# A change to a kernel

A Trainium2 kernel in raw Bass. Each change is traced through the code before it is run; then its result is given, and at the end why.

## The inputs

The reference program's inputs, by name, type and shape:

~~~text
x: float32 [8, 256, 128]
ctx_1024: float32 [8, 1601, 128]
L0_xattn_Wq: float32 [128, 1024]
L0_xattn_Wk: float32 [128, 1024]
L0_xattn_Wv: float32 [128, 1024]
L0_xattn_Wo: float32 [1024, 128]
L0_ffn_gate_weight: float32 [8, 128]
L0_ffn_W1: float32 [8, 128, 512]
L0_ffn_b1: float32 [8, 512]
L0_ffn_W2: float32 [8, 512, 128]
L0_ffn_b2: float32 [8, 128]
L0_ffn_Ws1: float32 [128, 512]
L0_ffn_bs1: float32 [512]
L0_ffn_Ws2: float32 [512, 128]
L0_ffn_bs2: float32 [128]
L1_xattn_Wq: float32 [128, 128]
L1_xattn_bq: float32 [128]
L1_xattn_Wk: float32 [128, 128]
L1_xattn_bk: float32 [128]
L1_xattn_Wv: float32 [128, 128]
L1_xattn_bv: float32 [128]
L1_xattn_Wr: float32 [128, 128]
L1_xattn_br: float32 [128]
L1_ffn_base_W: float32 [128, 128]
L1_ffn_base_b: float32 [128]
L1_ffn_shared_A: float32 [16, 128]
L1_ffn_shared_B: float32 [128, 16]
L1_ffn_routed_A: float32 [6, 16, 128]
L1_ffn_routed_B: float32 [6, 128, 16]
L1_ffn_router_W: float32 [6, 128]
L1_ffn_router_b: float32 [6]
~~~

## The kernel

This version passes the check below. Parts that the changes do not touch are left out, as marked.

~~~python
import concourse.bass as bass
from concourse import mybir
from contextlib import ExitStack
import math
F32 = mybir.dt.float32
F32R = mybir.dt.float32r
BF16 = mybir.dt.bfloat16
U32 = mybir.dt.uint32
ACT = mybir.ActivationFunctionType
ALU = mybir.AluOpType
AX = mybir.AxisListType
P = 128
B, S, D = 8, 256, 128
N = 1601
H, HD = 16, 64
NC = -(-N // P)
LAST = N - (NC - 1) * P
TILES = B * S // P
# ... lines 19 to 22 left out
def f32(ap):
    return ap.bitcast(F32)
# ... lines 25 to 59 left out
class MoeTensors:
    def __init__(self, nc, es, E, F):
        def sb(name, shape, dt=F32):
            return es.enter_context(nc.sbuf_tensor("m_" + name, shape, dt))
        FC = F // P
        self.ROWS = FC * (E + 1) + (E + 1) + E
        self.K = [sb("K_hi", [P, 2, NC * P], F32R), sb("K_lo", [P, 2, NC * P], F32R)]
        self.xT = [k[:, :, :].rearrange("p a n -> p (a n)")[:, 0:B * S] for k in self.K]
        self.W1 = [sb("W1_hi0", [P, F], F32R), sb("W1_lo0", [P, F], F32R)]
        self.W2 = [sb("W2_hi0", [P, F], F32R), sb("W2_lo0", [P, F], F32R)]
        self.smallT = sb("smallT", [P, self.ROWS])
# ... lines 71 to 76 stand in the diff
            return es.enter_context(nc.sbuf_tensor("f_" + name, shape, dt))
        ER = E * RK
# ... lines 79 to 82 left out
        self.xT = sb("xT", [P, B * S])
# ... lines 84 to 91 left out
def attention_0(nc, x, ctx_in, wq, wk, wv, wo, moe_small, ws1, ws2, M, XS, ident):
    GROUPS = 4
    PAIRS = H // 2 // GROUPS
    STEPS = NC
    STAGES = GROUPS * B
    PIECES = [(0, 402), (402, 400), (802, 400), (1202, 400)]
    K_PIECES = PIECES[:3] + [(1202, NC * P - 1202)]
# ... lines 99 to 117 left out
        return 0 if kind in ("pv", "recip", "shift", "scan", "xn", "stat", "aggr", "rstd", "scale") else 1
# ... lines 119 to 127 left out
        first, middle, last = [[[] for _ in range(STEPS)] for _ in range(3)]
# ... lines 129 to 198 left out
        return sum(uses(kind) for slot in slots for _, kind, _ in slot)
# ... lines 200 to 205 left out
    def numbered(slots, use):
        out = []
        for slot in slots:
            row = []
            for s, kind, i in slot:
                row.append((s, kind, i, use if uses(kind) else None))
                use += uses(kind)
            out.append(row)
        return out
# ... lines 215 to 218 left out
    with ExitStack() as es:
        def sb(name, shape, dt=F32):
            return es.enter_context(nc.sbuf_tensor("a_" + name, shape, dt))
        def sem(name):
            return es.enter_context(nc.semaphore("a_" + name))
        c_nat = sb("c_nat", [P, NC, D])
        cT = [[sb(f"cT_{part}{i}", [P, NC * P], F32R) for part in ("hi", "lo")] for i in range(2)]
# ... lines 226 to 231 left out
        Wq = [sb("Wq_hi", [P, H * HD], F32R), sb("Wq_lo", [P, H * HD], F32R)]
# ... lines 233 to 266 left out
        Sc = es.enter_context(nc.psum_tensor("a_scores", [P, 2, PAIRS * S], F32))
        PV = es.enter_context(nc.psum_tensor("a_pv", [P, 2, PAIRS * S], F32))
        X = es.enter_context(nc.psum_tensor("a_work", [P, BANKS, 512], F32))
        x_loaded, rest_loaded, c_loaded = sem("x_loaded"), sem("rest_loaded"), sem("c_loaded")
# ... lines 271 to 279 left out
        consts, pick_ready = sem("consts"), sem("pick_ready")
# ... lines 281 to 354 left out
            def body(it, c):
                b = c // GROUPS + 1
                if c % GROUPS == 0 and (it is not None or 0 < b < B) and c > 0:
                    taken(sp, it, items_of(plan(proj_plan(c - 1)), c - 1, ("proj",))[0])
                    load_residual(at(it, 2, b), b % 2)
                if c % GROUPS == 2 and (it is not None or b + 1 < B):
                    taken(sp, it, items_of(plan(c), b, ("cxT",))[0])
                    sp.nop(nofuse=True)
                    sp.wait_ge(col_done, at(it, 4, 2 * b + 2))
                    load_context(at(it, 2, b + 1))
# ... lines 365 to 377 left out
            def link(ins):
                chain[0] += 1
                ins.then_inc(pool_chain, 1)
                pool.wait_ge(pool_chain, chain[0])
# ... lines 382 to 441 left out
        def _(pe):
            def split_product(out, a, b, cols_a, cols_b):
                nc.tensor.matmul(out, a[0][:, cols_a], b[0][:, cols_b], start=True, stop=False)
                nc.tensor.matmul(out, a[0][:, cols_a], b[1][:, cols_b], start=False, stop=False)
                return nc.tensor.matmul(out, a[1][:, cols_a], b[0][:, cols_b], start=False, stop=True)
# ... lines 447 to 464 left out
            def item(it, s, kind, i, use):
# ... lines 466 to 521 left out
                elif kind == "ml":
                    all_taken(pe, None, items_of(plan(STAGES - 1), STAGES, ("mT",))[0:i + 1])
                    taken(pe, None, items_of(plan(STAGES - 1), STAGES, ("mw",))[0])
                    E = M.gwT[0].shape[1]
# ... lines 526 to 565 left out
            def body(it, c):
                for j, slot in enumerate(plan(c)):
                    if j + 1 < STEPS:
                        scores(it, c, j + 1)
                    elif has_next(it, c):
                        scores(it, c + 1, 0)
                    for s, kind, i, use in slot:
                        if kind == "pv":
                            pv(it, *previous(c, j))
                            pv(it, c, j)
                        elif use is not None:
                            item(it, s, kind, i, use)
# ... lines 578 to 648 left out
            def exp(it, c, j):
                act.wait_ge(scores_done, steps_of(it, c, j + 1))
                if j == 0 and c % GROUPS == 0:
                    act.wait_ge(col_done, at(it, 4, 2 * (c // GROUPS) + 2))
                if c > 0 or j >= 4:
                    act.wait_ge(pv_done, steps_of(it, c, j - 3))
                    added = c * (STEPS - 1) + max(j - 4, 1) if j >= 4 else (c - 1) * (STEPS - 1) + j + STEPS - 4
                    act.wait_ge(den_added, at(it, (STEPS - 1) * TURN, added))
                nc.scalar.activation(probs[:, buffer(c, j), :].rearrange("p (o n) -> p o n", o=2), Sc[:, :, :], ACT.Exp,
                                     bias=mask_col[:, c // GROUPS % 2, j:j + 1]).then_inc(probs_done, 1)
# ... lines 659 to 686 left out
        def _(dve):
            chain = [0]
            def link(ins):
                chain[0] += 1
                ins.then_inc(dve_chain, 1)
                dve.wait_ge(dve_chain, chain[0])
# ... lines 693 to 720 left out
            def item(it, s, kind, i, use):
# ... lines 722 to 820 left out
                elif kind == "ml":
                    n = len(m_tiles(i))
                    E = M.gwT[0].shape[1]
# ... lines 824 to 826 left out
            def body(it, c):
                for j, slot in enumerate(plan(c)):
                    if c == 0 and j == STD_STEP + 2:
                        dve.wait_ge(rest_std, 1)
                        nc.vector.reciprocal(stats[:, 1, REST], stats[:, 1, REST]).then_inc(rest_std, 1)
                    if c == 0 and j == STEPS - 1:
                        dve.wait_ge(xn_all, 1)
                    for s, kind, i, use in slot:
                        item(it, s, kind, i, use)
            for s, kind, i, use in prologue_items():
                item(None, s, kind, i, use)
            stages(dve, body)
# ... lines 839 to 845 stand in the diff
    FC = F // P
# ... lines 847 to 851 left out
    LATE = slice(TILES - 2, TILES)
    NORMED, LOGITS = 3, 5
    ROUND_AT = [10 + 3 * r for r in range(ROUNDS)]
# ... lines 855 to 860 stand in the diff
        def sem(name):
            return es.enter_context(nc.semaphore("m_" + name))
# ... lines 863 to 865 left out
        xT, smallT, gwT, logits, bit_steps = M.xT, M.smallT, M.gwT, M.logits, M.bit_steps
# ... lines 867 to 882 left out
        before = sb("before", [P, P], BF16)
# ... lines 884 to 896 left out
        Y = es.enter_context(nc.psum_tensor("m_y", [P, 2, 512], F32))
        R = es.enter_context(nc.psum_tensor("m_route", [P, 2, 512], F32))
        found = R[:, 1, 300:301].bitcast(U32)
        threshold = sb("threshold", [P, 1])
        w_loaded = [sem("w_loaded0"), sem("w_loaded1")]
        consts = sem("consts")
        dve_chain = sem("dve_chain")
        var_ready, std_ready, xn_ready = sem("var_ready"), sem("std_ready"), sem("xn_ready")
        xT_filled, xT_hi_done, xT_done = sem("xT_filled"), sem("xT_hi_done"), sem("xT_done")
# ... lines 906 to 911 left out
        w_split = sem("w_split")
# ... lines 913 to 926 stand in the diff
            if it is not None or c * STEPS + k >= 4:
# ... lines 928 to 932 left out
        def _(sp):
            def load_weights(c, up, down):
                sp.dma_start(w1_raw[:, c % 2, :], up).then_inc(w_loaded[c % 2], 16)
                sp.dma_start(w2_raw[:, c % 2, :].rearrange("p (k d) -> p k d", d=D),
                             down.rearrange("(k p) d -> p k d", p=P)).then_inc(w_loaded[c % 2], 16)
# ... lines 938 to 947 left out
            def body(it, c):
                e = at(it, 2, c)
                if it is not None or c > 1:
                    sp.wait_ge(w_split, at(it, 8, 4 * c - 4))
                    load_weights(c + 1, w1[e, :, :], w2[e, :, :])
                if it is not None or c > 1:
                    sp.wait_ge(y_taken, at(it, 2 * TG, c * TG))
                if it is None and c == 2:
                    sp.wait_ge(raw_scaled, TG)
# ... lines 957 to 971 stand in the diff
                raw, W = ((w1_raw, W1), (w2_raw, W2))[n]
                if n == 0:
                    pool.wait_ge(w_loaded[c % 2], at(it, 32, 32 * ((c + 1) // 2)))
# ... lines 975 to 979 left out
                nc.gpsimd.tensor_tensor(W[c % 2][1][:, :], raw[:, c % 2, :], f32(W[c % 2][0][:, :]),
                                        ALU.subtract).then_inc(w_split, 1)
            def body(it, c):
# ... lines 983 to 988 left out
                if it is None and c == 2:
                    for tg in range(TG):
# ... lines 991 to 1002 stand in the diff
        @block.tensor
        def _(pe):
            def late_transposes():
# ... lines 1006 to 1008 left out
                last.then_inc(xT_filled, 1)
            def late_logits():
                pe.wait_ge(xT_done, 1)
                for t in range(2):
                    out, cols = R[:, 0, t * E:(t + 1) * E], slice((TILES - 2 + t) * P, (TILES - 1 + t) * P)
# ... lines 1014 to 1028 left out
            def down(it, c, k):
# ... lines 1030 to 1033 left out
                out, W, cols = Y[:, tg % 2, :], W2[c % 2], slice(fc * P, (fc + 1) * P)
# ... lines 1035 to 1038 left out
            def body(it, c):
                for k in range(STEPS):
                    up(it, c, k)
                    if it is None and c < 2:
                        routing(2 * (c * STEPS + k))
                    if k >= LAG:
                        down(it, c, k - LAG)
                    elif c > 0:
# ... lines 1047 to 1052 stand in the diff
                if g == LOGITS:
                    late_logits()
                if g in ROUND_AT:
                    pe.wait_ge(counted, 3 * (ROUND_AT.index(g) + 1))
                    nc.tensor.matmul(R[:, 1, 0:3], ones_b[:, :], above[:, :], start=True, stop=True)\
                      .then_inc(summed, 1)
                if g == TIES:
                    pe.wait_ge(ties_ready, 2)
                    nc.tensor.matmul(R[:, 0, 0:1], ones_b[:, :], n_greater[:, :], start=True, stop=True)
                    nc.tensor.matmul(R[:, 0, P:2 * P], ones_b[:, :], equal[:, :], start=True, stop=True)
                    nc.tensor.matmul(R[:, 0, 2 * P:3 * P], before[:, :], equal[:, :], start=True,
                                     stop=True).then_inc(ties_summed, 1)
# ... lines 1065 to 1071 stand in the diff
            pe.wait_ge(added, E * TG)
# ... lines 1073 to 1078 left out
        def _(act):
            act.wait_ge(var_ready, 1)
            nc.scalar.activation(stats[:, :, 1], stats[:, :, 1], ACT.Sqrt).then_inc(std_ready, 1)
            act.wait_ge(xT_filled, 1)
            nc.scalar.activation(xT[0][:, (TILES - 2) * P:T], R[:, 1, 0:2 * P], ACT.Copy).then_inc(xT_hi_done, 1)
# ... lines 1084 to 1100 left out
        def _(dve):
            chain = [0]
            def link(ins):
                chain[0] += 1
                ins.then_inc(dve_chain, 1)
                dve.wait_ge(dve_chain, chain[0])
# ... lines 1107 to 1113 left out
            for t in range(2):
                nc.vector.tensor_scalar(xn[:, t, :], XS[:, TILES - 2 + t, :], stats[:, t, 0:1], stats[:, t, 1:2],
                                        ALU.subtract, ALU.mult).then_inc(xn_ready, 1)
            dve.wait_ge(xT_hi_done, 1)
# ... lines 1118 to 1123 left out
            nc.vector.tensor_tensor(logits[:, :, :], logits[:, :, :], bc(top[:, 0, :], E), ALU.subtract).then_inc(centred, 1)
            dve.wait_ge(exped, 1)
            link(nc.vector.tensor_reduce(top[:, 1, :], logits[:, :, :], AX.X, ALU.add))
            link(nc.vector.reciprocal(top[:, 1, :], top[:, 1, :]))
# ... lines 1128 to 1134 stand in the diff
                for j in range(3):
                    nc.vector.tensor_scalar(junk[:, j, :], flat, f32(candidates[:, j:j + 1]), None, ALU.is_ge, ALU.add,
# ... lines 1137 to 1195 left out
            def body(it, c):
                for k in range(STEPS):
# ... lines 1198 to 1200 left out
                    if it is None and c == 2 and k in RAW_AT:
                        tg = RAW_AT.index(k)
# ... lines 1203 to 1205 left out
                        nc.vector.tensor_tensor(raw_y[:, tg, :], raw_y[:, tg, :], gate_rows[:, 1, tg * 512:(tg + 1) * 512],
                                                ALU.mult).then_inc(raw_scaled, 1)
# ... lines 1208 to 1211 left out
                    if k % FC == FC - 1:
                        if k >= FC:
                            take_y(it, c, k // FC - 1)
                        elif c > 0:
# ... lines 1216 to 1221 stand in the diff
                dve.wait_ge(accT_filled, g + 1)
# ... lines 1223 to 1236 stand in the diff
        return 2 * (c > 0) + 8 * (c + 1 < STAGES) + 8 * (c + 2 < STAGES) + EARLY // 4 * (c + 1 == STAGES)
    def numbered(items, use):
        out = []
        for c, kind, i in items:
            takes = kind in ("cT", "angle", "max", "den", "proj", "fT")
# ... lines 1242 to 1253 stand in the diff
        slots = [[] for _ in range(SLOTS)]
# ... lines 1255 to 1274 left out
        use, out = first_use(c), []
        for slot in slots:
            row = [(kind, i, use) for _, kind, i, use in numbered([(c, kind, i) for kind, i in slot], use)]
# ... lines 1278 to 1280 left out
    with ExitStack() as es:
        def sb(name, shape, dt=F32):
            return es.enter_context(nc.sbuf_tensor("b_" + name, shape, dt))
        def sem(name):
            return es.enter_context(nc.semaphore("b_" + name))
        xn = sb("xn", [P, TILES, D])
        parts = sb("parts", [P, TILES, 6])
# ... lines 1288 to 1306 stand in the diff
        maxes = sb("maxes", [P, 2, 8])
# ... lines 1308 to 1314 left out
        ones_b = sb("ones_b", [P, P], BF16)
# ... lines 1316 to 1334 stand in the diff
        den_added, norm_done = sem("den_added"), sem("norm_done")
# ... lines 1336 to 1339 left out
        def filled(eng, it, use):
            eng.wait_ge(bank_full[use % 2], at(it, TURN // 2, use // 2 + 1))
        def taken(eng, it, use):
            eng.wait_ge(bank_free[use % 2], at(it, TURN // 2, use // 2 + 1))
# ... lines 1344 to 1360 left out
        def rows_of(j, k):
            return LAST if 2 * j + k == NC - 1 else P
        def chunks_of(j):
# ... lines 1364 to 1375 stand in the diff
                sp.dma_start(dst[0:LAST, NC - 1, :], ctx_in[b, (NC - 1) * P:N, :]).then_inc(loaded, 16)
# ... lines 1377 to 1385 stand in the diff
                if angles:
                    load_for_transposes(it, c + 2)
                if c > 0 and maxima:
                    sp.wait_ge(pv_done, step_of(it, c, 0))
                    load(c_nat[:, (c + 1) % 2, :, :], at(it, 2, c + 1), c_loaded[(c + 1) % 2])
            stages(sp, body)
            for dst, src in ffn_loads:
# ... lines 1393 to 1399 stand in the diff
                s, (off, w) = prep_of(c, "k_hi"), PIECES[i]
                pool.wait_ge(k_hi_done, at(it, 8, 4 * s + i + 1))
                nc.gpsimd.tensor_tensor(K[s % 2][1][:, off:off + w], cosT[:, i, :w],
                                        f32(K[s % 2][0][:, off:off + w]), ALU.subtract).then_inc(k_lo_done, 1)
            def body(it, c):
                slots = the_plan(it, c)
                for j in range(STEPS):
                    if 0 < j < STEPS - 1:
                        add_probs(it, c, j)
                    for kind, i, use in slots[2 * j] + slots[2 * j + 1]:
                        if kind == "k_hi":
                            k_low(it, c, i)
            def add_probs(it, c, j):
# ... lines 1413 to 1420 left out
                nc.gpsimd.tensor_tensor(den[:, :], first, probs[:, j % 4, :], ALU.add).then_inc(den_added, 1)
            for c, kind, i, use in PROLOGUE:
                if kind == "k_hi":
                    k_low(None, c, i)
# ... lines 1425 to 1454 stand in the diff
                    taken(pe, it, use - 2)
                out = X[:, bank, :]
                if kind == "cT":
                    pe.wait_ge(c_in_loaded, at(it, 64, 32 * (s + 1)))
# ... lines 1459 to 1461 left out
                elif kind == "angle":
                    off, w = PIECES[i]
                    last = split_product(out[:, :w], Wkr, cT, slice(0, D), slice(off, off + w))
                elif kind == "max":
                    off, w = PIECES[i % 4]
# ... lines 1467 to 1520 left out
            def body(it, c):
                tail, maxima, angles = flags(it, c)
                slots = the_plan(it, c)
                for j in range(STEPS):
                    for k in range(2):
# ... lines 1526 to 1529 left out
                            qk(it, c + 1, j + 2 - STEPS, k)
# ... lines 1531 to 1557 stand in the diff
                    filled(act, it, use)
                    w = min(4, NC - 4 * i) * P
                    nc.scalar.activation(cT[0][:, i * 512:i * 512 + w], X[:, use % 2, :w], ACT.Copy)\
                      .then_inc(c_hi_done, 1)
                elif kind == "cos":
                    w = PIECES[i][1]
                    act.wait_ge(angle_steps, at(it, 24, 12 * s + 3 * i + 3))
# ... lines 1565 to 1580 left out
            def exp(it, c, j):
# ... lines 1582 to 1590 left out
                rows, cols = rows_of(j, 0) if chunks_of(j) == 1 else P, chunks_of(j) * S
                nc.scalar.activation(probs[0:rows, j % 4, 0:cols], Sc[0:rows, j % 4, 0:cols], ACT.Exp)\
                  .then_inc(probs_done, 1)
            def body(it, c):
                tail, maxima, angles = flags(it, c)
                slots = the_plan(it, c)
                for j in range(STEPS):
                    if j + 1 < STEPS:
                        exp(it, c, j + 1)
                    elif maxima:
                        exp(it, c + 1, 0)
# ... lines 1602 to 1610 stand in the diff
            chain = [0]
            def link(ins):
                chain[0] += 1
# ... lines 1614 to 1636 stand in the diff
                dve.wait_ge(qs_ready, at(it, 4, 2 * s + 1))
                nc.vector.tensor_tensor(Qs[s % 2][1][:, :], rows, f32(Qs[s % 2][0][:, :]), ALU.subtract)\
                  .then_inc(qs_ready, 1)
            def item(it, c, kind, i, use):
# ... lines 1641 to 1644 left out
                elif kind == "cT":
                    w = min(4, NC - 4 * i) * P
                    cols = slice(i * 512, i * 512 + w)
# ... lines 1648 to 1710 left out
                elif kind == "fscale":
                    for t in range(4 * i, 4 * i + 4):
                        nc.vector.tensor_scalar(FT.xn[:, t, :], XS[:, t, :], FT.stats[:, t, 0:1], FT.stats[:, t, 1:2],
                                                ALU.subtract, ALU.mult).then_inc(f_scaled, 1)
# ... lines 1715 to 1717 left out
            def body(it, c):
# ... lines 1719 to 1726 stand in the diff
def ffn_1(nc, E, RK, FT, XS, ident, out):
    ER = E * RK
    T = B * S
    ROWS = ER + E
    with ExitStack() as es:
        def sb(name, shape, dt=F32):
            return es.enter_context(nc.sbuf_tensor("f_" + name, shape, dt))
        def sem(name):
            return es.enter_context(nc.semaphore("f_" + name))
        xn, parts, stats, xT = FT.xn, FT.parts, FT.stats, FT.xT
# ... lines 1737 to 1752 left out
        consts, dve_chain = sem("consts"), sem("dve_chain")
        var_ready, std_ready, xn_ready = sem("var_ready"), sem("std_ready"), sem("xn_ready")
        small_filled, small_done, wb_filled, wb_done = sem("small_filled"), sem("small_done"), sem("wb_filled"), sem("wb_done")
        xT_filled, xT_done = sem("xT_filled"), sem("xT_done")
# ... lines 1757 to 1856 left out
            def link(ins):
                chain[0] += 1
                ins.then_inc(dve_chain, 1)
                dve.wait_ge(dve_chain, chain[0])
# ... lines 1861 to 1909 left out
def two_layers(nc, x, ctx_1024, L0_xattn_Wq, L0_xattn_Wk, L0_xattn_Wv, L0_xattn_Wo, L0_ffn_gate_weight, L0_ffn_W1,
# ... lines 1911 to 1914 left out
    with ExitStack() as es:
        XS = es.enter_context(nc.sbuf_tensor("tokens", [P, TILES, D], F32))
        ident = es.enter_context(nc.sbuf_tensor("ident", [P, P], F32))
        E, F = L0_ffn_W1.shape[0], L0_ffn_W1.shape[2]
        FC = F // P
        B2, GW = FC * (E + 1), FC * (E + 1) + E + 1
        M = MoeTensors(nc, es, E, F)
        moe_small = [(slice(0, FC), L0_ffn_bs1.rearrange("(k p) -> k p", p=P)),
                     (slice(FC, B2), L0_ffn_b1.rearrange("e (k p) -> (e k) p", p=P)),
                     (slice(B2, B2 + 1), L0_ffn_bs2.rearrange("(a d) -> a d", a=1)),
# ... lines 1925 to 1931 stand in the diff
        ffn_loads = [(FT.small[ER:FT.ROWS, :], L1_ffn_router_W),
                     (FT.small[0:ER, :], L1_ffn_routed_A.rearrange("e r d -> (e r) d")),
                     (FT.base[:, :], L1_ffn_base_W), (FT.sa[:, :], L1_ffn_shared_A), (FT.sbn[:, :], L1_ffn_shared_B),
# ... lines 1935 to 1942 stand in the diff
        'L1_xattn_bq', 'L1_xattn_Wk', 'L1_xattn_bk', 'L1_xattn_Wv', 'L1_xattn_bv', 'L1_xattn_Wr', 'L1_xattn_br',
# ... lines 1944 to 1946 left out
def kernel(**inputs):
# ... lines 1948 to 1953 left out
    for name in _INS:
        a = _np.ascontiguousarray(inputs[name])
        arrays[f"in_{name}_dram"] = a
        args.append(nc.dram_tensor(f"in_{name}_dram", a.shape, _mybir.dt.from_np(a.dtype), kind="ExternalInput").ap())
    for i, (shape, dtype) in enumerate(_OUTS):
        dt = _mybir.dt.from_np(_np.dtype(dtype))
        args.append(nc.dram_tensor(f"out_{i}_dram", shape, dt, kind="ExternalOutput").ap())
# ... lines 1961 to 1963 left out
~~~

## The check

Each version is built for the chip and then run in the instruction-level simulator with its race detector on. The run must end, and the outputs must be finite and agree with the reference within bounds. A version can fail by a data race, a semaphore race, a deadlock, NaN or inf, wrong values, a read of memory that it has not written, or a refusal by the build. The simulator fills memory that was never written with NaN and refuses most reads of bytes that still belong to an earlier tile. The race detector takes semaphore waits and drains, with what follows from them, as order. Queue order serves between TensorE's matmuls and transposes, except in the row-tile case below; on another engine it does not order a compute instruction's write after an earlier compute instruction's read, whatever the distance. It also counts as data races, when nothing orders them, two engines on one PSUM bank and 32-partition quadrant, reads included; two matmuls from different row tiles of one tiling mode into one bank and quadrant; and two Pool instructions in which different Q7 cores both read or both write the same 16 partitions, the cores being counted from each operand's start partition. A wait on an engine's compute instruction covers its earlier compute instructions. Most reads of SBUF or PSUM bytes last written under another tensor's name are refused, padding included.

## Change 1, to the kernel above

~~~diff
--- before.py
+++ after.py
@@ -71,6 +71,28 @@
         self.gwT = [sb("gwT_hi", [P, E], F32R), sb("gwT_lo", [P, E], F32R)]
         self.logits = sb("logits", [P, TILES, E])
         self.bit_steps = sb("bit_steps", [P, MOE_ROUNDS, 3], U32)
+PIECES_1 = [(0, 402), (402, 400), (802, 400), (1202, 400)]
+ROUND = float(3 << 22)
+class ContextTensors:
+    def __init__(self, nc, es):
+        def sb(name, shape, dt=F32):
+            return es.enter_context(nc.sbuf_tensor("b_" + name, shape, dt))
+        def sem(name):
+            return es.enter_context(nc.semaphore("b_" + name))
+        self.w_raw = sb("w_raw", [P, 4, D])
+        self.wkT = sb("wkT", [P, D])
+        self.Wq = [sb("Wq_hi", [P, D], F32R), sb("Wq_lo", [P, D], F32R)]
+        self.Wkr = [sb("Wkr_hi", [P, D], F32R), sb("Wkr_lo", [P, D], F32R)]
+        self.b_rows = sb("b_rows", [3, D])
+        self.b_cols = sb("b_cols", [P, 3])
+        self.bv_row = sb("bv_row", [1, D])
+        self.turn = sb("turn", [P, 2])
+        self.c_in = sb("c_in", [P, NC, D])
+        self.cT = [sb("cT_hi", [P, NC * P], F32R), sb("cT_lo", [P, NC * P], F32R)]
+        self.turns = sb("turns", [P, 4, 402])
+        self.whole = sb("whole", [P, 4, 402])
+        self.w_loaded, self.c_in_loaded = sem("w_loaded"), sem("c_in_loaded")
+        self.c_hi_done, self.angle_steps = sem("c_hi_done"), sem("angle_steps")
 class FfnTensors:
     def __init__(self, nc, es, E, RK):
         def sb(name, shape, dt=F32):
@@ -839,7 +861,7 @@
             for i in range(4):
                 item(None, STAGES - 1, "recip", i, None)
             item(None, STAGES - 1, "proj", 0, first_use(STAGES) + 1)
-def moe_0(nc, w1, w2, M, XS, ident):
+def moe_0(nc, w1, w2, M, next_loads, ctx_in, CT, XS, ident):
     E, F = w1.shape[0], w1.shape[2]
     T = B * S
     TOPK = T * 2
@@ -855,6 +877,8 @@
     TIES, GATES = ROUND_AT[-1] + 3, ROUND_AT[-1] + 5
     POOL_CUTS = STEPS + 8
     RAW_AT = range(6, 10)
+    PREPARED = [("wT", 0), ("wkr", 0)] + [("cT", i) for i in range(4)] + [("angle", i) for i in range(4)]
+    PREPARE_AT = {(E - 1, 2 + 2 * n) if n < 7 else (E, 2 * (n - 7)): item for n, item in enumerate(PREPARED)}
     with ExitStack() as es:
         def sb(name, shape, dt=F32):
             return es.enter_context(nc.sbuf_tensor("m_" + name, shape, dt))
@@ -913,14 +937,17 @@
         up_done, gelu_done, hi_done, lo_done = sem("up_done"), sem("gelu_done"), sem("hi_done"), sem("lo_done")
         down_done, y_taken, added = sem("down_done"), sem("y_taken"), sem("added")
         accT_filled, accT_added = sem("accT_filled"), sem("accT_added")
+        prep_full, prep_taken, wkT_done = sem("prep_full"), sem("prep_taken"), sem("wkT_done")
+        wq_steps, rounded = sem("wq_steps"), sem("rounded")
         block = es.enter_context(nc.Block())
         def experts(eng, body):
             for c in range(4):
                 body(None, c)
-            with eng.Fori(0, E // 2 - 2) as it:
+            with eng.Fori(0, E // 2 - 3) as it:
                 for c in (4, 5):
                     body(it, c)
-            body(None, E)
+            for c in range(E - 2, E + 1):
+                body(None, c)
         def step_of(it, c, k):
             return at(it, 2 * STEPS, c * STEPS + k)
         def cut(engine, waiting, it, c, k):
@@ -957,15 +984,22 @@
                 load_gate(c + 1, e)
             for c in (1, 2, 3):
                 body(None, c)
+            for dst, src in next_loads:
+                sp.dma_start(dst, src).then_inc(CT.w_loaded, 16)
+            sp.wait_ge(consts, 1)
+            sp.dma_start(CT.c_in[:, 0:NC - 1, :],
+                         ctx_in[0, 0:(NC - 1) * P, :].rearrange("(c p) d -> p c d", p=P)).then_inc(CT.c_in_loaded, 16)
+            sp.dma_start(CT.c_in[0:LAST, NC - 1, :], ctx_in[0, (NC - 1) * P:N, :]).then_inc(CT.c_in_loaded, 16)
             with sp.Fori(0, E // 2 - 2) as it:
                 for c in (4, 5):
                     body(it, c)
         @block.gpsimd
         def _(pool):
+            nc.gpsimd.memset(CT.c_in[:, NC - 1, :], 0.0).then_inc(consts, 1)
             nc.gpsimd.memset(ones_b[:, :], 1.0).then_inc(consts, 1)
             nc.gpsimd.memset(before[:, :], 1.0).then_inc(consts, 1)
             nc.gpsimd.memset(zeros[:, :], 0.0).then_inc(consts, 1)
-            pool.wait_ge(consts, 3)
+            pool.wait_ge(consts, 4)
             nc.gpsimd.affine_select(out=before[:, :], in_=before[:, :], compare_op=ALU.is_gt, fill=0.0,
                                     base=0, pattern=[[1, P]], channel_multiplier=-1).then_inc(consts, 1)
             def split(it, c, n):
@@ -991,12 +1025,30 @@
                         cols = acc[:, tg * 512:(tg + 1) * 512]
                         pool.wait_ge(raw_scaled, tg + 1)
                         nc.gpsimd.tensor_tensor(cols, cols, raw_y[:, tg, :], ALU.add).then_inc(added, 1)
+                if c == E - 1 and it is None:
+                    query_weights()
                 if c >= 2:
                     for tg in range(TG):
+                        if c == E and tg > 0:
+                            finish_turns(tg - 1)
                         cols = acc[:, tg * 512:(tg + 1) * 512]
                         pool.wait_ge(y_taken, at(it, 2 * TG, c * TG + tg + 1))
                         pool.wait_ge(added, at(it, 2 * TG, (c - 2) * TG + tg + 1))
                         nc.gpsimd.tensor_tensor(cols, cols, gated[:, tg % 2, :], ALU.add).then_inc(added, 1)
+                if c == E and it is None:
+                    finish_turns(3)
+            def query_weights():
+                pool.wait_ge(CT.w_loaded, 128)
+                nc.gpsimd.tensor_copy(CT.Wq[0][:, :], CT.w_raw[:, 0, :]).then_inc(wq_steps, 1)
+                pool.wait_ge(wq_steps, 1)
+                nc.gpsimd.tensor_tensor(CT.Wq[1][:, :], CT.w_raw[:, 0, :], f32(CT.Wq[0][:, :]), ALU.subtract)\
+                  .then_inc(wq_steps, 1)
+            def finish_turns(i):
+                t, n = CT.turns[:, i, :PIECES_1[i][1]], CT.whole[:, i, :PIECES_1[i][1]]
+                pool.wait_ge(rounded, i + 1)
+                nc.gpsimd.tensor_tensor(t, t, n, ALU.subtract).then_inc(CT.angle_steps, 1)
+                pool.wait_ge(CT.angle_steps, 3 * i + 1)
+                nc.gpsimd.tensor_scalar(t, t, 0.5, -0.5, ALU.min, ALU.max).then_inc(CT.angle_steps, 2)
             for n in range(2):
                 split(None, 1, n)
             experts(pool, body)
@@ -1047,6 +1099,33 @@
                         down(it, c - 1, STEPS + k - LAG)
                     if it is None and c < 2:
                         routing(2 * (c * STEPS + k) + 1)
+                    if it is None and (c, k) in PREPARE_AT:
+                        prepare(*PREPARE_AT[c, k])
+            def prepare(kind, i):
+                use = PREPARED.index((kind, i))
+                if use >= 2:
+                    pe.wait_ge(prep_taken, use - 1)
+                out = R[:, use % 2, :]
+                if kind == "wT":
+                    pe.wait_ge(CT.w_loaded, 128)
+                    nc.tensor.transpose(out[:, 0:D], CT.w_raw[:, 1, :], ident[:, :])
+                    last = nc.tensor.transpose(out[:, D:D + 3], CT.b_rows[:, :], ident[0:3, 0:3])
+                elif kind == "wkr":
+                    pe.wait_ge(wkT_done, 2)
+                    nc.tensor.matmul(out[:, 0:D], CT.wkT[:, :], CT.w_raw[:, 2, :], start=True, stop=True)
+                    last = nc.tensor.matmul(out[:, D:D + 1], CT.w_raw[:, 2, :], CT.b_cols[:, 1:2], start=True, stop=True)
+                elif kind == "cT":
+                    pe.wait_ge(CT.c_in_loaded, 32)
+                    for ch in range(4 * i, min(4 * i + 4, NC)):
+                        last = nc.tensor.transpose(out[:, ch % 4 * P:(ch % 4 + 1) * P], CT.c_in[:, ch, :], ident[:, :])
+                elif kind == "angle":
+                    off, w = PIECES_1[i]
+                    cols = slice(off, off + w)
+                    pe.wait_ge(prep_taken, PREPARED.index(("cT", 3)) + 1)
+                    nc.tensor.matmul(out[:, :w], CT.Wkr[0][:, :], CT.cT[0][:, cols], start=True, stop=False)
+                    nc.tensor.matmul(out[:, :w], CT.Wkr[0][:, :], CT.cT[1][:, cols], start=False, stop=False)
+                    last = nc.tensor.matmul(out[:, :w], CT.Wkr[1][:, :], CT.cT[0][:, cols], start=False, stop=True)
+                last.then_inc(prep_full, 1)
             def routing(g):
                 if g == NORMED:
                     late_transposes()
@@ -1065,7 +1144,7 @@
                 if g == GATES:
                     pe.wait_ge(gate_ready, 1)
                     nc.tensor.transpose(R[:, 1, P:2 * P], gate[:, :], ident[:, :]).then_inc(gateT_filled, 1)
-            pe.wait_ge(consts, 4)
+            pe.wait_ge(consts, 5)
             experts(pe, body)
             for k in range(STEPS - LAG, STEPS):
                 down(None, E, k)
@@ -1128,7 +1207,7 @@
             link(nc.vector.tensor_tensor(scores[:, :, :].rearrange("p e t -> p t e"), logits[:, :, :],
                                          bc(top[:, 1, :], E), ALU.mult))
             flat = scores[:, :, :].rearrange("p e t -> p (e t)")
-            dve.wait_ge(consts, 4)
+            dve.wait_ge(consts, 5)
             link(nc.vector.memset(found, 0))
             link(nc.vector.tensor_copy(candidates[:, :], bit_steps[:, 0, :]))
             def count():
@@ -1216,6 +1295,38 @@
                             take_y(it, c - 1, TG - 1)
                     if it is None and c < 2:
                         routing(2 * g + 1)
+                    if it is None and (c, k) in PREPARE_AT:
+                        prepare(*PREPARE_AT[c, k])
+            def prepare(kind, i):
+                use = PREPARED.index((kind, i))
+                out = R[:, use % 2, :]
+                dve.wait_ge(prep_full, use + 1)
+                if kind == "wT":
+                    nc.vector.tensor_copy(CT.wkT[:, :], out[:, 0:D]).then_inc(wkT_done, 1)
+                    nc.vector.tensor_copy(CT.b_cols[:, :], out[:, D:D + 3]).then_inc(wkT_done, 1)
+                    dve.wait_ge(wkT_done, 2)
+                    dve.nop(nofuse=True).then_inc(prep_taken, 1)
+                elif kind == "wkr":
+                    link(nc.vector.tensor_copy(CT.Wkr[0][:, :], out[:, 0:D]))
+                    link(nc.vector.tensor_tensor(CT.turn[:, 0:1], out[:, D:D + 1], CT.b_cols[:, 2:3], ALU.add))
+                    link(nc.vector.tensor_scalar(CT.turn[:, 1:2], CT.turn[:, 0:1], 1.0 / (2.0 * math.pi), 0.25, ALU.mult,
+                                                 ALU.add))
+                    nc.vector.tensor_tensor(CT.Wkr[1][:, :], out[:, 0:D], f32(CT.Wkr[0][:, :]), ALU.subtract)\
+                      .then_inc(prep_taken, 1)
+                elif kind == "cT":
+                    w = min(4, NC - 4 * i) * P
+                    cols = slice(i * 512, i * 512 + w)
+                    nc.vector.tensor_copy(CT.cT[0][:, cols], out[:, :w]).then_inc(CT.c_hi_done, 1)
+                    dve.wait_ge(CT.c_hi_done, i + 1)
+                    nc.vector.tensor_tensor(CT.cT[1][:, cols], out[:, :w], f32(CT.cT[0][:, cols]), ALU.subtract)\
+                      .then_inc(prep_taken, 1)
+                elif kind == "angle":
+                    w = PIECES_1[i][1]
+                    t, n = CT.turns[:, i, :w], CT.whole[:, i, :w]
+                    nc.vector.tensor_scalar(t, out[:, :w], 1.0 / (2.0 * math.pi), CT.turn[:, 1:2], ALU.mult, ALU.add)\
+                      .then_inc(prep_taken, 1)
+                    dve.wait_ge(prep_taken, use + 1)
+                    nc.vector.tensor_scalar(n, t, ROUND, ROUND, ALU.add, ALU.subtract).then_inc(rounded, 1)
             experts(dve, body)
             take_y(None, E, TG - 1)
             for g in range(4):
@@ -1223,14 +1334,13 @@
                 rows = XS[:, 4 * g:4 * g + 4, :]
                 nc.vector.tensor_tensor(rows, rows, U[:, g, :].rearrange("p (t d) -> p t d", d=D), ALU.add)\
                   .then_inc(accT_added, 1)
-def attention_1(nc, ctx_in, wq, bq, wk, bk, wv, bv, wr, br, ffn_loads, FT, XS, ident):
+def attention_1(nc, ctx_in, ffn_loads, CT, FT, XS, ident):
     STEPS = (NC + 1) // 2
     SLOTS = 2 * STEPS
     STAGES = B
-    PIECES = [(0, 402), (402, 400), (802, 400), (1202, 400)]
+    PIECES = PIECES_1
     EARLY = TILES - 4
     TWO_PI = 6.2831850
-    ROUND = float(3 << 22)
     def prep_of(c, kind):
         return c + 2 if kind in ("cT", "angle") else c + 1
     def uses_of(c):
@@ -1242,12 +1352,11 @@
             out.append((c, kind, i, use if takes else None))
             use += takes
         return out
-    PROLOGUE = numbered([(-2, kind, i) for kind in ("cT", "angle") for i in range(4)] +
-                        [(-1, kind, i) for kind in ("cos", "k_hi") for i in range(4)] +
-                        [(-1, "max", i) for i in range(8)] + [(-1, "shift", 0)] +
-                        [(-1, kind, i) for kind in ("cT", "angle") for i in range(4)], 0)
+    PROLOGUE = numbered([(-1, kind, i) for kind in ("cos", "k_hi") for i in range(4)] +
+                        [(-1, "max", i) for i in range(8)] + [(-1, "shift", 0)], 0)
+    NEXT_CONTEXT = numbered([(-1, kind, i) for kind in ("cT", "angle") for i in range(4)], 8)
     def first_use(c):
-        return 24 + sum(map(uses_of, range(c)))
+        return 16 + sum(map(uses_of, range(c)))
     COS, K_HI, MAX, SHIFT = [1, 1, 1, 1], [3, 4, 5, 6], [4, 5, 6, 7, 8, 8, 9, 9], 9
     TRANSPOSE, ANGLE = [6, 7, 9, 10], [9, 10, 11, 12]
     def plan(c, tail, maxima, angles):
@@ -1288,19 +1397,9 @@
         stats = sb("stats", [P, TILES, 2])
         xT = [sb("xT_hi", [P, B * S], F32R), sb("xT_lo", [P, B * S], F32R)]
         Qf = sb("Qf", [P, B * S])
-        w_raw = sb("w_raw", [P, 4, D])
-        wkT = sb("wkT", [P, D])
-        Wq = [sb("Wq_hi", [P, D], F32R), sb("Wq_lo", [P, D], F32R)]
-        Wkr = [sb("Wkr_hi", [P, D], F32R), sb("Wkr_lo", [P, D], F32R)]
-        b_rows = sb("b_rows", [3, D])
-        b_cols = sb("b_cols", [P, 3])
-        bv_row = sb("bv_row", [1, D])
-        turn = sb("turn", [P, 2])
-        c_in = sb("c_in", [P, NC, D])
+        w_raw, Wq, Wkr, b_cols, bv_row, turn = CT.w_raw, CT.Wq, CT.Wkr, CT.b_cols, CT.bv_row, CT.turn
+        c_in, cT, turns, whole = CT.c_in, CT.cT, CT.turns, CT.whole
         c_nat = sb("c_nat", [P, 2, NC, D])
-        cT = [sb("cT_hi", [P, NC * P], F32R), sb("cT_lo", [P, NC * P], F32R)]
-        turns = sb("turns", [P, 4, 402])
-        whole = sb("whole", [P, 4, 402])
         cosT = sb("cosT", [P, 4, 402])
         K = [[sb(f"K_{part}{i}", [P, NC * P], F32R) for part in ("hi", "lo")] for i in range(2)]
         Qs = [[sb(f"Qs_{part}{i}", [P, S], F32R) for part in ("hi", "lo")] for i in range(2)]
@@ -1316,19 +1415,16 @@
         Sc = es.enter_context(nc.psum_tensor("b_scores", [P, 4, 512], F32))
         PV = es.enter_context(nc.psum_tensor("b_pv", [P, 2, 512], F32))
         X = es.enter_context(nc.psum_tensor("b_work", [P, 2, 512], F32))
-        w_loaded, c_in_loaded, c_loaded = sem("w_loaded"), sem("c_in_loaded"), [sem("c_loaded0"), sem("c_loaded1")]
+        c_in_loaded, c_loaded = CT.c_in_loaded, [sem("c_loaded0"), sem("c_loaded1")]
         consts, dve_chain = sem("consts"), sem("dve_chain")
         row_stats = sem("row_stats")
         var_ready, std_ready, xn_ready = sem("var_ready"), sem("std_ready"), sem("xn_ready")
-        wT_filled, wT_done = sem("wT_filled"), sem("wT_done")
-        wkr_filled, w_ready = sem("wkr_filled"), sem("w_ready")
         xT_filled, xT_hi_done, xT_done = sem("xT_filled"), sem("xT_hi_done"), sem("xT_done")
         q_filled, q_done = sem("q_filled"), sem("q_done")
         bank_full = [sem("bank0_full"), sem("bank1_full")]
         bank_free = [sem("bank0_free"), sem("bank1_free")]
         qs_ready = sem("qs_ready")
-        c_hi_done = sem("c_hi_done")
-        angle_steps = sem("angle_steps")
+        c_hi_done, angle_steps = CT.c_hi_done, CT.angle_steps
         cos_done, k_hi_done, k_lo_done = sem("cos_done"), sem("k_hi_done"), sem("k_lo_done")
         shift_steps = sem("shift_steps")
         scores_done, probs_done, pv_done = sem("scores_done"), sem("probs_done"), sem("pv_done")
@@ -1364,12 +1460,6 @@
             return min(2, NC - 2 * j)
         @block.sync
         def _(sp):
-            for i, w in enumerate((wq, wk, wr, wv)):
-                sp.dma_start(w_raw[:, i, :], w).then_inc(w_loaded, 16)
-            for i, b in enumerate((bq, bk, br)):
-                sp.dma_start(b_rows[i:i + 1, :], b.rearrange("(a d) -> a d", a=1)).then_inc(w_loaded, 16)
-            sp.dma_start(bv_row[:, :], bv.rearrange("(a d) -> a d", a=1)).then_inc(w_loaded, 16)
-            sp.wait_ge(consts, 1)
             def load(dst, b, loaded):
                 sp.dma_start(dst[:, 0:NC - 1, :],
                              ctx_in[b, 0:(NC - 1) * P, :].rearrange("(c p) d -> p c d", p=P)).then_inc(loaded, 16)
@@ -1377,9 +1467,8 @@
             def load_for_transposes(it, s):
                 sp.wait_ge(c_hi_done, at(it, 8, 4 * s))
                 load(c_in[:, :, :], at(it, 2, s), c_in_loaded)
-            load(c_in[:, :, :], 0, c_in_loaded)
+            load_for_transposes(None, 1)
             load(c_nat[:, 0, :, :], 0, c_loaded[0])
-            load_for_transposes(None, 1)
             load(c_nat[:, 1, :, :], 1, c_loaded[1])
             def body(it, c):
                 tail, maxima, angles = flags(it, c)
@@ -1393,7 +1482,6 @@
                 sp.dma_start(dst, src).then_inc(FT.loaded, 16)
         @block.gpsimd
         def _(pool):
-            nc.gpsimd.memset(c_in[:, NC - 1, :], 0.0).then_inc(consts, 1)
             nc.gpsimd.memset(ones[:, :], 1.0).then_inc(consts, 1)
             nc.gpsimd.memset(ones_b[:, :], 1.0).then_inc(consts, 1)
             def k_low(it, c, i):
@@ -1425,30 +1513,27 @@
             stages(pool, body)
         @block.tensor
         def _(pe):
-            pe.wait_ge(w_loaded, 128)
-            nc.tensor.transpose(X[:, 0, 0:D], w_raw[:, 1, :], ident[:, :])
-            nc.tensor.transpose(X[:, 0, D:D + 3], b_rows[:, :], ident[0:3, 0:3]).then_inc(wT_filled, 1)
-            pe.wait_ge(wT_done, 2)
-            nc.tensor.matmul(X[:, 1, 0:D], wkT[:, :], w_raw[:, 2, :], start=True, stop=True)
-            nc.tensor.matmul(X[:, 1, D:D + 1], w_raw[:, 2, :], b_cols[:, 1:2], start=True, stop=True)\
-              .then_inc(wkr_filled, 1)
-            for g in range(4):
+            def split_product(out, a, b, cols_a, cols_b, stop=True):
+                nc.tensor.matmul(out, a[0][:, cols_a], b[0][:, cols_b], start=True, stop=False)
+                nc.tensor.matmul(out, a[0][:, cols_a], b[1][:, cols_b], start=False, stop=False)
+                return nc.tensor.matmul(out, a[1][:, cols_a], b[0][:, cols_b], start=False, stop=stop)
+            def transposes(g):
                 pe.wait_ge(xn_ready, 4 * (g + 1))
                 for t in range(4):
                     last = nc.tensor.transpose(Sc[:, g, t * P:(t + 1) * P], xn[:, 4 * g + t, :], ident[:, :])
                 last.then_inc(xT_filled, 1)
-            pe.wait_ge(w_ready, 2)
-            def split_product(out, a, b, cols_a, cols_b, stop=True):
-                nc.tensor.matmul(out, a[0][:, cols_a], b[0][:, cols_b], start=True, stop=False)
-                nc.tensor.matmul(out, a[0][:, cols_a], b[1][:, cols_b], start=False, stop=False)
-                return nc.tensor.matmul(out, a[1][:, cols_a], b[0][:, cols_b], start=False, stop=stop)
-            for g in range(4):
+            def queries(g):
                 pe.wait_ge(xT_done, g + 1)
                 if g >= 2:
                     pe.wait_ge(q_done, g - 1)
                 split_product(PV[:, g % 2, :], Wq, xT, slice(0, D), slice(g * 512, (g + 1) * 512)).then_inc(q_filled, 1)
-            pe.wait_ge(w_ready, 5)
-            pe.wait_ge(q_done, 4)
+            transposes(0)
+            transposes(1)
+            queries(0)
+            transposes(2)
+            transposes(3)
+            for g in range(1, 4):
+                queries(g)
             def item(it, c, kind, i, use):
                 bank, s = use % 2, prep_of(c, kind)
                 if use >= 2:
@@ -1531,27 +1616,22 @@
                         for kind, i, use in slots[2 * j + k]:
                             if use is not None:
                                 item(it, c, kind, i, use)
-            pe.wait_ge(consts, 3)
+            pe.wait_ge(consts, 2)
             for c, kind, i, use in PROLOGUE:
                 if use is not None:
                     item(None, c, kind, i, use)
             for j in range(2):
                 for k in range(2):
                     qk(None, 0, j, k)
+            pe.wait_ge(q_done, 4)
+            for c, kind, i, use in NEXT_CONTEXT:
+                item(None, c, kind, i, use)
             stages(pe, body)
             for n, kind in enumerate(("den", "proj")):
                 item(None, STAGES, kind, 0, first_use(STAGES) + n)
         @block.scalar
         def _(act):
             layer_norm_on_scalar(nc, act, stats, var_ready, std_ready)
-            for g in range(4):
-                act.wait_ge(xT_filled, g + 1)
-                nc.scalar.activation(xT[0][:, g * 512:(g + 1) * 512], Sc[:, g, :], ACT.Copy).then_inc(xT_hi_done, 1)
-            act.wait_ge(wT_done, 2)
-            for g in range(4):
-                act.wait_ge(q_filled, g + 1)
-                nc.scalar.activation(Qf[:, g * 512:(g + 1) * 512], PV[:, g % 2, :], ACT.Identity, bias=b_cols[:, 0:1])\
-                  .then_inc(q_done, 1)
             def item(it, c, kind, i, use):
                 s = prep_of(c, kind)
                 if kind == "cT":
@@ -1602,9 +1682,29 @@
                     for slot in slots[2 * j:2 * j + 2]:
                         for kind, i, use in slot:
                             item(it, c, kind, i, use)
-            for c, kind, i, use in PROLOGUE:
+            def x_high(g):
+                act.wait_ge(xT_filled, g + 1)
+                nc.scalar.activation(xT[0][:, g * 512:(g + 1) * 512], Sc[:, g, :], ACT.Copy).then_inc(xT_hi_done, 1)
+            def queries(g):
+                act.wait_ge(q_filled, g + 1)
+                nc.scalar.activation(Qf[:, g * 512:(g + 1) * 512], PV[:, g % 2, :], ACT.Identity, bias=b_cols[:, 0:1])\
+                  .then_inc(q_done, 1)
+            def prologue(wanted):
+                for c, kind, i, use in PROLOGUE:
+                    if kind == wanted:
+                        item(None, c, kind, i, use)
+            prologue("cos")
+            x_high(0)
+            x_high(1)
+            prologue("k_hi")
+            queries(0)
+            x_high(2)
+            x_high(3)
+            for g in range(1, 4):
+                queries(g)
+            exp(None, 0, 0)
+            for c, kind, i, use in NEXT_CONTEXT:
                 item(None, c, kind, i, use)
-            exp(None, 0, 0)
             stages(act, body)
         @block.vector
         def _(dve):
@@ -1614,23 +1714,13 @@
                 ins.then_inc(dve_chain, 1)
                 dve.wait_ge(dve_chain, chain[0])
             layer_norm(nc, dve, link, XS, xn, parts, stats, row_stats, var_ready, std_ready, xn_ready)
-            dve.wait_ge(wT_filled, 1)
-            nc.vector.tensor_copy(wkT[:, :], X[:, 0, 0:D]).then_inc(wT_done, 1)
-            nc.vector.tensor_copy(b_cols[:, :], X[:, 0, D:D + 3]).then_inc(wT_done, 1)
-            link(nc.vector.tensor_copy(Wq[0][:, :], w_raw[:, 0, :]))
-            nc.vector.tensor_tensor(Wq[1][:, :], w_raw[:, 0, :], f32(Wq[0][:, :]), ALU.subtract).then_inc(w_ready, 2)
-            dve.wait_ge(wkr_filled, 1)
-            link(nc.vector.tensor_copy(Wkr[0][:, :], X[:, 1, 0:D]))
-            nc.vector.tensor_tensor(Wkr[1][:, :], X[:, 1, 0:D], f32(Wkr[0][:, :]), ALU.subtract).then_inc(w_ready, 1)
-            link(nc.vector.tensor_tensor(turn[:, 0:1], X[:, 1, D:D + 1], b_cols[:, 2:3], ALU.add))
-            nc.vector.tensor_scalar(turn[:, 1:2], turn[:, 0:1], 1.0 / (2.0 * math.pi), 0.25, ALU.mult, ALU.add)\
-              .then_inc(w_ready, 2)
-            for g in range(4):
+            def x_low(g):
                 cols = slice(g * 512, (g + 1) * 512)
                 dve.wait_ge(xT_hi_done, g + 1)
                 nc.vector.tensor_tensor(xT[1][:, cols], Sc[:, g, :], f32(xT[0][:, cols]), ALU.subtract).then_inc(xT_done, 1)
-            dve.wait_ge(q_done, 4)
-            dve.wait_ge(w_ready, 5)
+            for g in range(4):
+                x_low(g)
+            dve.wait_ge(q_done, 1)
             def take_q(it, s):
                 rows = Qf[:, bass.ds(at(it, 2 * S, s * S), S)]
                 nc.vector.tensor_copy(Qs[s % 2][0][:, :], rows).then_inc(qs_ready, 1)
@@ -1719,8 +1809,9 @@
                 for slot in the_plan(it, c):
                     for kind, i, use in slot:
                         item(it, c, kind, i, use)
-            for c, kind, i, use in PROLOGUE:
+            for c, kind, i, use in PROLOGUE + NEXT_CONTEXT:
                 item(None, c, kind, i, use)
+            dve.wait_ge(q_done, 4)
             stages(dve, body)
             for n, (kind, use) in enumerate((("den", first_use(STAGES)), ("norm", None), ("proj", first_use(STAGES) + 1))):
                 item(None, STAGES, kind, 0, use)
@@ -1925,7 +2016,12 @@
                      (slice(B2 + 1, GW), L0_ffn_b2), (slice(GW, M.ROWS), L0_ffn_gate_weight)]
         attention_0(nc, x, ctx_1024, L0_xattn_Wq, L0_xattn_Wk, L0_xattn_Wv, L0_xattn_Wo, moe_small, L0_ffn_Ws1,
                     L0_ffn_Ws2, M, XS, ident)
-        moe_0(nc, L0_ffn_W1, L0_ffn_W2, M, XS, ident)
+        CT = ContextTensors(nc, es)
+        next_loads = [(CT.w_raw[:, i, :], w) for i, w in enumerate((L1_xattn_Wq, L1_xattn_Wk, L1_xattn_Wr, L1_xattn_Wv))]
+        next_loads += [(CT.b_rows[i:i + 1, :], row.rearrange("(a d) -> a d", a=1))
+                       for i, row in enumerate((L1_xattn_bq, L1_xattn_bk, L1_xattn_br))]
+        next_loads.append((CT.bv_row[:, :], L1_xattn_bv.rearrange("(a d) -> a d", a=1)))
+        moe_0(nc, L0_ffn_W1, L0_ffn_W2, M, next_loads, ctx_1024, CT, XS, ident)
         RE, RK = L1_ffn_routed_A.shape[0], L1_ffn_routed_A.shape[1]
         ER = RE * RK
         FT = FfnTensors(nc, es, RE, RK)
@@ -1935,8 +2031,7 @@
                      (FT.rb[:, :, :], L1_ffn_routed_B.rearrange("e o r -> o e r")),
                      (FT.rbT[ER:ER + 1, :], L1_ffn_base_b.rearrange("(a d) -> a d", a=1)),
                      (FT.router_col[ER:FT.ROWS, :], L1_ffn_router_b.rearrange("(d a) -> d a", a=1))]
-        attention_1(nc, ctx_1024, L1_xattn_Wq, L1_xattn_bq, L1_xattn_Wk, L1_xattn_bk, L1_xattn_Wv, L1_xattn_bv,
-                    L1_xattn_Wr, L1_xattn_br, ffn_loads, FT, XS, ident)
+        attention_1(nc, ctx_1024, ffn_loads, CT, FT, XS, ident)
         ffn_1(nc, RE, RK, FT, XS, ident, out)
 _INS = ['x', 'ctx_1024', 'L0_xattn_Wq', 'L0_xattn_Wk', 'L0_xattn_Wv', 'L0_xattn_Wo', 'L0_ffn_gate_weight', 'L0_ffn_W1',
         'L0_ffn_b1', 'L0_ffn_W2', 'L0_ffn_b2', 'L0_ffn_Ws1', 'L0_ffn_bs1', 'L0_ffn_Ws2', 'L0_ffn_bs2', 'L1_xattn_Wq',
~~~

### Trace

1. Inventory of the diff.
   - `ContextTensors` (CT) now owns `w_raw, wkT, Wq, Wkr, b_rows, b_cols, bv_row, turn, c_in, cT, turns, whole` and four semaphores.
   - `moe_0`: `PREPARE_AT`, six new semaphores, and experts E-2 to E unrolled.
   - SP loads the weights and context 0. Pool memsets the c_in pad and `consts` moves from 4 to 5. Pool gains `query_weights` and `finish_turns`.
   - PE and DVE gain `prepare` on the R banks.
   - `attention_1`: shorter `PROLOGUE`, `NEXT_CONTEXT`, `first_use` 24 to 16, consts 3 to 2, and reordered PE/ACT/DVE starts.
   - `two_layers` builds CT and `next_loads`.

2. Expert ranges. `Fori(0, E // 2 - 3)` over c = 4, 5 covers 4..E-3, and `range(E - 2, E + 1)` covers E-2, E-1, E. Nothing is skipped. SP keeps its own `E // 2 - 2` loop, so it loads the same experts. `at(None, n, v)` takes absolute values, as `body(None, E)` already did. Printed guards such as `it is None and c < 2` and `c == 2` do not fire for the new unrolled bodies. The Pool lines that decide whether expert c+1 is split (983 to 988) are left out, so their guard cannot be read.

3. Consts in `moe_0`. The Pool memset of `CT.c_in[:, NC - 1, :]` comes first, then three more, then `wait_ge(consts, 4)`, then `affine_select` makes 5. PE and DVE wait 5. SP waits 1 before loading chunk 12. Could another increment satisfy that 1? Every printed increment is on Pool, where the c_in memset is first, and a wait on an engine's compute instruction covers its earlier compute instructions. The load writes rows 0..64 (LAST = 65), and rows 65..127 stay zero.

4. Loads. `next_loads` has 4 + 3 + 1 = 8 DMAs, 128 in all, matching both `wait_ge(CT.w_loaded, 128)`. Context 0 is two DMAs, 32, matching `wait_ge(CT.c_in_loaded, 32)`. The Trainium skill's DMA bandwidth and descriptors page says only the full count means all data landed. Both waits are full counts, with no later DMA on these semaphores in this phase.

5. PSUM use of R. Uses 0..9 alternate banks. Use n >= 2 waits `prep_taken >= n - 1`, so use n-2 in the same bank is drained.
   - wT: both DVE copies increment `wkT_done`, DVE waits 2, then a nop increments `prep_taken`. The PSUM page warns that a nop increment does not mean earlier engine work finished; here the wait before it supplies completion.
   - wkr: the two earlier PSUM reads go through `link`, and the last read increments.
   - cT: the first read is covered by `wait_ge(CT.c_hi_done, i + 1)`, and the second increments.
   - angle: one read, which increments.
   
   Do old R readers survive to expert E-1? The routing calls printed for PE and DVE run only for c < 2, and the y_taken and Y traffic of later experts separates them. Some reader lines are left out.

6. Contents. The cT widths are 512, 512, 512, 128 = 1664 columns, all written. Angle columns end at 1602, and PE waits `prep_taken >= 6`, that is, cT 3 taken. `turn[:, 1:2]` is linked before use as a scalar. In the angle item, DVE waits `prep_taken, use + 1` before reading t, so the same-engine read is ordered. The wkT and b_cols reads in PE wait `wkT_done 2`.

7. Can PE and DVE block one another? The prepared steps are k = 2, 4, ..., 14 in E-1, then 0, 2, 4 in E. That fits if STEPS exceeds 14, which `RAW_AT = range(6, 10)` and four groups suggest. PE at k = 4 needs DVE k = 2; PE at k = 14 needs DVE k = 12. With FC = 4, DVE has then passed `take_y(c, 1)` at k = 11, which needs down step 7. PE has issued that by k = 14 if LAG is at most 7. LAG is not printed; the existing take_y placement implies a small one. No cycle appears.

8. Pool in expert E. `finish_turns(0)` comes after tg = 0, which waits for `take_y(E, 0)`, at DVE k = 7. All four rounds were issued by DVE k = 4, so `rounded >= i + 1` is reachable. Each piece adds 1 + 2 = 3 to `angle_steps`, with a wait on 3i + 1 between the in-place operations. The total 12 matches ACT's `12 * s + 3 * i + 3` for s = 0. `query_weights` waits `wq_steps 1` before reading Wq[0]. All operands are SBUF, which Pool may access.

9. Handover to `attention_1`. `c_hi_done` is 4 at entry, so `load_for_transposes(None, 1)` passes. Its loads raise `c_in_loaded` to 64 = 32 * (1 + 1). The pad is untouched, under the same tensor name. The removed w_ready, wT and wkr waits guarded bytes now finished in the earlier block.

10. Bank numbering. `PROLOGUE` keeps max uses 0..7, `NEXT_CONTEXT` takes 8..15, and `first_use(0)` = 16. Parity is unchanged. cos, k_hi and shift take no use, by the `takes` tuple.

11. New start order. PE: T0, T1, Q0, T2, T3, Q1..Q3. ACT: cos, high 0, high 1, k_hi, Q0, high 2, high 3, Q1..Q3. DVE: low 0..3, wait `q_done 1`. Q0 needs low 0, which needs high 0. High 2 needs T2, which follows PE's Q0. PE's Q2 needs `q_done 1`. This drains.

12. Removed `pe.wait_ge(q_done, 4)` before the items. max writes X. qk writes Sc, whose DVE and ACT readers are finished because Q3 waited `xT_done 4`. PV is rewritten only after the moved wait. DVE's `q_done 1` covers Qf columns 0..511, enough for context 0. `wait_ge(q_done, 4)` precedes its stages.

13. ACT now runs `exp(None, 0, 0)` before `NEXT_CONTEXT`. PE issues the qk calls before `NEXT_CONTEXT` too, and DVE handles shift before its cT items. If ACT did work for max or shift it would now be skipped; its item lines 1565 to 1580 are left out. PE's consts wait of 2 equals the two remaining memsets.

14. Space. CT adds 2048 + 512 + 1024 + 1024 + 512 + 12 + 512 + 8 + 6656 + 13312 + 6432 + 6432 = 38484 bytes per partition to the MoE and FFN phases. `attention_1` merely moves them. The phase totals cannot be formed. PSUM gains nothing.

15. Weighing. No printed line leads to a fault. The riskiest new access is the reuse of R banks by `prepare`, closed by `pe.wait_ge(prep_taken, use - 1)` and by each `prep_taken` increment sitting on the last read or behind a completion wait. Residual doubt sits in the unseen Pool split guard, the old R readers and the SBUF total. The forecast is a pass.

Verdict before the run: it passes the check (chance of passing: 78 in 100).

### Result

The version passed the check. It also gave the right result on a Trainium2 chip.

## Why change 1 passed

A near version failed with a data race:

~~~text
RaceCondition: Single-core race (core 0)
READ(b_turns) without proper synchronization with prior op WRITE(b_turns) which is Pool instruction #590, but this READ is only synchronized with Pool instructions through #587.
Prior Instruction I-24775 :  PL TensorTensor wait:S[b_angle_steps]>=1 out=[dt.float32@b_turns_set:[[1608, 128], [1, 402]]] in=[dt.float32@b_turns_set:[[1608, 128], [1, 402]], dt.float32@b_whole_set:[[1608, 128], [1, 402]]] op=AluOpType.subtract  update:S[b_angle_steps]++1
[cut]
~~~

From that version to this one:

~~~diff
--- before.py
+++ after.py
@@ -938,5 +938,6 @@
         down_done, y_taken, added = sem("down_done"), sem("y_taken"), sem("added")
         accT_filled, accT_added = sem("accT_filled"), sem("accT_added")
-        prep_full, prep_taken, wkT_done, wkr_steps = sem("prep_full"), sem("prep_taken"), sem("wkT_done"), sem("wkr_steps")
+        prep_full, prep_taken, wkT_done = sem("prep_full"), sem("prep_taken"), sem("wkT_done")
+        wq_steps, rounded = sem("wq_steps"), sem("rounded")
         block = es.enter_context(nc.Block())
         def experts(eng, body):
@@ -1039,14 +1040,14 @@
             def query_weights():
                 pool.wait_ge(CT.w_loaded, 128)
-                nc.gpsimd.tensor_copy(CT.Wq[0][:, :], CT.w_raw[:, 0, :]).then_inc(wkr_steps, 1)
-                pool.wait_ge(wkr_steps, 1)
+                nc.gpsimd.tensor_copy(CT.Wq[0][:, :], CT.w_raw[:, 0, :]).then_inc(wq_steps, 1)
+                pool.wait_ge(wq_steps, 1)
                 nc.gpsimd.tensor_tensor(CT.Wq[1][:, :], CT.w_raw[:, 0, :], f32(CT.Wq[0][:, :]), ALU.subtract)\
-                  .then_inc(wkr_steps, 1)
+                  .then_inc(wq_steps, 1)
             def finish_turns(i):
                 t, n = CT.turns[:, i, :PIECES_1[i][1]], CT.whole[:, i, :PIECES_1[i][1]]
+                pool.wait_ge(rounded, i + 1)
+                nc.gpsimd.tensor_tensor(t, t, n, ALU.subtract).then_inc(CT.angle_steps, 1)
                 pool.wait_ge(CT.angle_steps, 3 * i + 1)
-                nc.gpsimd.tensor_tensor(t, t, n, ALU.subtract).then_inc(CT.angle_steps, 1)
-                pool.wait_ge(CT.angle_steps, 3 * i + 2)
-                nc.gpsimd.tensor_scalar(t, t, 0.5, -0.5, ALU.min, ALU.max).then_inc(CT.angle_steps, 1)
+                nc.gpsimd.tensor_scalar(t, t, 0.5, -0.5, ALU.min, ALU.max).then_inc(CT.angle_steps, 2)
             for n in range(2):
                 split(None, 1, n)
@@ -1326,5 +1327,5 @@
                       .then_inc(prep_taken, 1)
                     dve.wait_ge(prep_taken, use + 1)
-                    nc.vector.tensor_scalar(n, t, ROUND, ROUND, ALU.add, ALU.subtract).then_inc(CT.angle_steps, 1)
+                    nc.vector.tensor_scalar(n, t, ROUND, ROUND, ALU.add, ALU.subtract).then_inc(rounded, 1)
             experts(dve, body)
             take_y(None, E, TG - 1)
~~~

The easiest place to break is `finish_turns`, where Pool subtracts into `t` and then clamps the same `t` in place. The read needs Pool's own subtract to have completed. Here `CT.angle_steps` is raised in this phase only by Pool, 1 then 2 per piece, so `pool.wait_ge(CT.angle_steps, 3 * i + 1)` can be met only by that subtract. DVE's rounding reports on `rounded`.

In the near version DVE's rounding also raised `CT.angle_steps`. DVE's `prepare` waits for no `finish_turns` step between pieces, so its first two roundings could bring the count to 2. Pool's `wait_ge(CT.angle_steps, 3 * i + 2)` for i = 0 then passes without the subtract.

The message names that subtract: Pool #590, I-24775, `wait:S[b_angle_steps]>=1`. It says the later read is ordered only through #587. The reader is cut off and is likely the clamp.

The rule comes from the message and the check: semaphore waits give order, and Pool queue order did not cover this read. The GPSIMD page states the stale read for partitions that a different core wrote; these operands start alike, so it does not show harm for this pair. The near version on a chip: not run.

The trace in hindsight. The forecast was right. Step 8 was the deciding place: it counted 1 + 2 = 3 per piece, 12 in all, and the wait on 3i + 1 between the in-place operations. It tested reachability of `rounded` but never said that DVE no longer raises `angle_steps`, which is what makes that wait safe. Step 15 instead named R bank reuse as riskiest.

Step 1 is false: "six new semaphores" in `moe_0`; the diff adds five (`prep_full`, `prep_taken`, `wkT_done`, `wq_steps`, `rounded`).

Steps 7 and 8 used FC = 4, and step 7 assumed a small LAG, which is not printed. Steps 2, 5, 13 and 14 left doubts on omitted lines: the split guard, old R readers, ACT items and SBUF total. The pass settles these for the check.

To carry over. When work is split so that two engines count on one semaphore, check whether the other engine's later increments can meet a wait meant for an engine's own in-place write; if they can, that wait orders nothing for the next read.
